# A change to a kernel

A Trainium2 kernel in raw Bass. Each change is traced through the code before it is run; then its result is given, and at the end why.

## The inputs

From the reference program:

~~~python
kernel_name = 'mk_metaformer_d2_conv_nchw128_r4_e8d652'
~~~

The reference program's inputs, by name, type and shape:

~~~text
x: float32 [8, 32, 64, 64]
L0_conv_w1_real: float32 [32, 32, 32, 32]
L0_conv_w1_imag: float32 [32, 32, 32, 32]
L0_conv_w2_real: float32 [32, 32, 32, 32]
L0_conv_w2_imag: float32 [32, 32, 32, 32]
L0_ffn_gate_w: float32 [16, 32]
L0_ffn_gate_b: float32 [16]
L0_ffn_weight1: float32 [16, 33, 128]
L0_ffn_weight2: float32 [16, 129, 32]
L1_conv_w_d: float32 [32, 32, 9]
L1_conv_b_d: float32 [32]
L1_conv_w_u: float32 [32, 32, 9]
L1_conv_b_u: float32 [32]
L1_conv_w_r: float32 [32, 32, 9]
L1_conv_b_r: float32 [32]
L1_conv_w_l: float32 [32, 32, 9]
L1_conv_b_l: float32 [32]
L1_ffn_gate_w: float32 [16, 32]
L1_ffn_gate_b: float32 [16]
L1_ffn_weight1: float32 [16, 33, 128]
L1_ffn_weight2: float32 [16, 129, 32]
~~~

## The kernel

This version passes the check below. Parts that the changes do not touch are left out, as marked.

~~~python
from contextlib import ExitStack
import numpy as np
import concourse.bass as bass
from concourse import mybir
B, C, H, W = 8, 32, 64, 64
P = 128
BL, BH = P // C, B * C // P
TOK = H * W
KY = W // 2
NE, NHID = 16, 128
Q = 4
HO = H // Q
TAPS = 9
NT = TOK // P
BANK = 512
NW = 4
WRUN = W // NW
HB, MO = B // 2, P // 2
KYC = 4
NCH = KY // KYC
X8 = H // 2 // Q
WCOLS = 2 * X8 * KYC * 2 * C
NF = BH * TOK
LN_C_EPS, LN_T_EPS = (1e-6, 1e-6), 1e-5
MASKED = -3.0e38
F32 = mybir.dt.float32
BF16 = mybir.dt.bfloat16
ALU = mybir.AluOpType
ACT = mybir.ActivationFunctionType
AX_X = mybir.AxisListType.X
def build_kernel(nc, x_in, dft, wspec, conv_w, conv_b, gate_w, gate_b, w1, w2, b2, own, out):
    with ExitStack() as ctx:
        def sb(name, shape, dt=F32):
            return ctx.enter_context(nc.sbuf_tensor(name, shape, dt))
        def sem(name):
            return ctx.enter_context(nc.semaphore(name))
        RA, RB, RCD = sb("RA", [P, NF]), sb("RB", [P, NF]), sb("RCD", [P, 2 * NF])
        RC, RD = RCD[:, 0:NF], RCD[:, NF:2 * NF]
        RE = sb("RE", [P, 3 * WCOLS])
        PS = ctx.enter_context(nc.psum_tensor("PS", [P, 8, BANK], F32))
        dft_sb = sb("dft_sb", [P, 6, P])
        centre, ident, fwd_w, fwd_h, inv_h, inv_w = (dft_sb[:, i, :] for i in range(6))
        own_sb = sb("own_sb", [P, B])
        conv_sb = sb("conv_sb", [P, 4, 3, P])
        convb_sb, negb_sb = sb("convb_sb", [P, 4]), sb("negb_sb", [P, 4])
        gate_sb = sb("gate_sb", [P, 2, BL * NE])
        proj = sb("proj", [P, 2, P + BL * NE])
        gateb_sb = sb("gateb_sb", [P, 2])
        w1_sb = sb("w1_sb", [C + 1, NE, NHID])
        w2_sb, b2_sb = sb("w2_sb", [P, 2, NE, C]), sb("b2_sb", [C, 2, NE])
        eps_sb = sb("eps_sb", [P, 2])
        sums, std, rstd = sb("sums", [P, 256]), sb("std", [P, 256]), sb("rstd", [P, 256])
        cand, top8 = sb("cand", [P, 4 * 8]), sb("top8", [P, 8])
        negmax, expsum, rsum = sb("negmax", [P, 1]), sb("expsum", [P, 1]), sb("rsum", [P, 1])
        ones = sb("ones", [1, C])
        rs_row, rs_rep = sb("rs_row", [1, P]), sb("rs_rep", [C, P])
        pooled = sb("pooled", [C + 1, B, NE])
        hid = sb("hid", [P, NE, B])
        eout = sb("eout", [C, B, NE])
        espread = sb("espread", [P, B, C])
        warm = sb("warm", [P, P], BF16)
        s_x = [sem(f"x_loaded{i}") for i in range(8)]
        s_dft, s_par = sem("dft_loaded"), sem("params_loaded")
# ... lines 64 to 67 left out
        s_gp, s_gpc = sem("gate_projected"), sem("gate_copied")
# ... lines 69 to 85 left out
        s_rt, s_rr = sem("rsum_turned"), sem("rsum_row_copied")
        s_rb, s_rp = sem("rsum_spread"), sem("rsum_rep_copied")
        s_pl, s_pc = sem("pooled_full"), sem("pooled_copied")
        s_h, s_g = sem("hidden_full"), sem("gelu_done")
        s_o, s_ob = sem("experts_full"), sem("experts_biased")
        s_ot, s_os = sem("experts_turned"), sem("experts_spread")
        s_sc, s_ad = sem("scatter_full"), sem("scatter_added")
        s_ff, s_fd = sem("follower_full"), sem("follower_drained")
        s_st, s_cv = sem("state_ready"), sem("conv_ready")
        s_row, s_arc, s_pad = sem("row_fetched"), sem("row_archived"), sem("state_zeroed")
        s_ph = [sem(f"columns_in{j}") for j in range(Q)]
        s_php = [sem(f"columns_in_pool{j}") for j in range(Q)]
        s_co = [sem(f"conv_out{i}") for i in range(NW)]
        s_cop = sem("conv_out_pool")
        s_x3, s_x3d, s_out = sem("conv_added_pool"), sem("conv_added_dve"), sem("stored")
        N_SET, N_PAR = 5, 7
        def blk(region, n):
            return region[:, n * P:(n + 1) * P]
        def banks(b0, nb):
            return PS[:, b0:b0 + nb, :].rearrange("p k c -> p (k c)")
        XB = RB[:, :].rearrange("p (s x z r q b) -> p s x z r q b", s=2, x=X8, z=2 * KYC, r=2, q=Q)
        Z = RCD[:, :].rearrange("p (c x w n) -> p c x w n", c=NCH, x=X8, w=2)
        V = RA[:, :].rearrange("p (c x a r n) -> p c x a r n", c=NCH, x=X8, a=2, r=2)
        V_of_b = RA[:, :].rearrange("p (c m b) -> p c m b", c=NCH, b=B)
        WR = RE[:, :].rearrange("p (s a x y n) -> p s a x y n", s=3, a=2, x=X8, y=KYC)
        imtmp = RE[:, 0:2 * 1024].rearrange("p (s n) -> p s n", s=2)
        square = RE[:, 2 * WCOLS:3 * WCOLS].rearrange("p (s n) -> p s n", s=2)
        LT = RD[:, 0:TOK].rearrange("p (t h n) -> p t h n", h=BH, t=NT)
        L = (RB[:, 0:TOK], RC[:, 0:TOK])
        L2, E = RD[:, 0:TOK], RD[:, TOK:2 * TOK]
        WTOK = RE[:, 0:WCOLS].rearrange("p (t n) -> p t n", t=NT)
        XW = RD.rearrange("p (i b o v) -> p i b o v", i=Q, b=B, o=HO)
        XV = RE[:, 0:NF].rearrange("p (j b o v) -> p j b o v", j=Q, b=B, o=HO)
        XF = RB[:, :].rearrange("p (v j b o) -> p (v j) b o", v=HO, j=Q, b=B)
        CO = RD.rearrange("p (k i w t o) -> p k i w t o", k=NW, i=Q, w=WRUN, t=BH)
        X3 = RA[:, :].rearrange("p (k t i w o) -> p k t i w o", k=NW, t=BH, i=Q, w=WRUN)
        state = RE[:, 2 * WCOLS + 3072:2 * WCOLS + 3072 + 4 * B * (HO + 2)].rearrange(
            "p (s b v) -> p s b v", s=4, b=B)
        rowb = RE[:, NF:NF + 4 * P].rearrange("p (s b v) -> p s b v", s=4, b=B)
        def by_run(ap, k):
            return ap.rearrange("p (o i w) -> p i w o", o=HO, i=Q)[:, :, W - WRUN * (k + 1):W - WRUN * k, :]
        G_T1 = 0
        G_LT = (8, 12)
        LN0, EX0 = (0, 16), (8, 24)
        POOL_GROUPS = (1, 3, 5)
        LNS, EXS = (0, 13), (8, 21)
        def slot(j):
            return banks(2 * (j % 4), 2)
        def wait_drained(eng, j):
            eng.wait_ge(s_da, j // 2 + 1)
            if j >= 1:
                eng.wait_ge(s_dd, (j + 1) // 2)
        def wait_one_drained(eng, j):
            eng.wait_ge(s_dd if j % 2 else s_da, j // 2 + 1)
        def turn_slot(g):
            return banks(2 * (g % 2), 2)
        def dft_slot(g):
            return banks(4 + 2 * (g % 2), 2)
        def f1_pairs(g, i):
            o = RC.rearrange("p (t k r h) -> p t h r k", t=BH, k=KY, r=2)[:, g // 4, 16 * (g % 4):16 * (g % 4) + 16]
            return [(o, i.rearrange("p (h r k) -> p h r k", r=2, k=KY))]
        def t1_pairs(j):
            g = j - G_T1
            return [(RA[:, 1024 * g:1024 * g + 1024], slot(j))]
        def xb_pairs(c, first):
            pairs = []
            for bl in (first, first + 1):
# ... lines 153 to 158 left out
        def z_bank(c, k):
            return RCD[:, 2048 * c + BANK * k:2048 * c + BANK * (k + 1)]
        def t2_pairs(c):
            pairs = []
            for bh in range(BH):
                o = RB[:, :].rearrange("p (t k b o) -> p t b k o", t=BH, k=KY, b=BL)[:, bh, :, KYC * c:KYC * c + KYC]
                i = turn_slot(c)[:, BANK * bh:BANK * (bh + 1)].rearrange("p (b y o) -> p b y o", b=BL, y=KYC)
                pairs.append((o, i))
            return pairs
        def if2_pairs(g):
            o = RD.rearrange("p (t h r k) -> p t k r h", t=BH, h=H, r=2)[:, g % 2, 8 * (g // 2):8 * (g // 2) + 8]
            return [(o, dft_slot(g).rearrange("p (k r h) -> p k r h", k=8, r=2))]
        def t3_pairs(g):
            return [(RB[:, 1024 * g:1024 * g + 1024], turn_slot(g))]
        def xw_pairs(g, i):
            i = i.rearrange("p (b o i v) -> p i b o v", b=BL, o=4, i=Q)
            return [(XW[:, k, :, 4 * (g % 4):4 * (g % 4) + 4, :].rearrange("p (b t) o v -> p t b o v", t=BH)[:, g // 4],
                     i[:, k]) for k in range(Q)]
        FED = (5, 9)
        def ln_slot(g):
            return banks(2 * (g % 4), 2)
        def lt_pair(l, j):
            g = j - G_LT[l]
            if l == 0:
                return L[0][:, 1024 * g:1024 * g + 1024], slot(j)
            return by_run(L[1], g), slot(j).rearrange("p (i w o) -> p i w o", i=Q, w=WRUN)
        def part(x, l, g):
            if l == 0:
                return x[:, 1024 * g:1024 * g + 1024]
            return x.rearrange("p (h w) -> p h w", w=W)[:, :, W - WRUN * (g + 1):W - WRUN * g]
        CW = (E, RC[:, TOK:2 * TOK])
        def centred(l, g):
            return RB[:, 1024 * (7 - g):1024 * (8 - g)] if l else RA[:, 1024 * g:1024 * g + 1024]
        def row_count(s, t):
            return 127 * (s // 2) + 63 * (s % 2) + t + 1
        def half_count(s, t, h):
            return 2 * row_count(s, t) - 1 + h
        def state_slot(s, u):
            return (u + 3 * (s % 2)) % 4
        def conv_bank(u, h):
            return PS[:, 2 * h + u % 2, 0:HB * HO].rearrange("p (b v) -> p b v", b=HB)
        def row_at(image, s, q, u):
            if s % 2:
                q, u = HO - 1 - q, Q - 1 - u
            if image is XF:
                return XF[:, bass.ds(Q * q + u, 1)].rearrange("p a b o -> p (a b) o")
            qs = bass.ds(q, 1)
            if image is XW:
                return XW[:, u, :, qs, :].rearrange("p b o v -> p b (o v)")
            return XV[:, u, :, :, qs].rearrange("p b o v -> p b (o v)")
        SRC, DST = (XW, XW, XV, XF), (XW, XW, XF, XF)
        MOVED = (5, 5, 4, 2)
        def on_pool(n, m):
            return m == 3 or (m == 2 and n % 2 == 0)
        def wait_columns(eng, j):
            share = sum(on_pool(j, i) for i in range(Q))
            eng.wait_ge(s_ph[j], 16 * (Q * len(MOVED) - share))
            eng.wait_ge(s_php[j], 16 * share)
        def move_rows(eng, n, mine, sems):
            o1 = HO - sum(MOVED[:n])
            o0 = o1 - MOVED[n]
            eng.wait_ge(s_arc, 63 + 63 - Q * o0)
            for j in range(Q):
                for i in range(Q):
                    if mine(j, i):
                        eng.dma_start(XV[C * i:C * i + C, j, :, o0:o1, :],
                                      XW[C * j:C * j + C, i, :, o0:o1, :]).then_inc(sems[j], 16)
        def move_columns(eng, v0, v1, mine, done):
            k = NW - 1 - v0 // (HO // NW)
            w0 = Q * v0 % WRUN
            eng.wait_ge(s_arc, 3 * 63 + 63 - Q * v0)
            for i in range(Q):
                for bl in range(BL):
                    if mine(i, bl):
                        eng.dma_start(CO[C * bl:C * bl + C, k, i, w0:w0 + Q * (v1 - v0)],
                                      XF[C * i:C * i + C, Q * v0:Q * v1, BH * bl:BH * bl + BH, :]
                                      ).then_inc(done, 16)
        def add_conv(eng, k, bh, done):
            eng.tensor_tensor(X3[:, k, bh], CO[:, k, :, :, bh], by_run(RC[:, TOK * bh:TOK * (bh + 1)], k),
                              ALU.add).then_inc(done, 1)
        block = ctx.enter_context(nc.Block())
        @block.sync
        def _(sp):
            for g in range(8):
                sp.dma_start(RA[:, 1024 * g:1024 * g + 1024], x_in[:, 1024 * g:1024 * g + 1024]).then_inc(s_x[g], 16)
            for c in range(2):
                sp.dma_start(RE[:, WCOLS * c:WCOLS * (c + 1)], wspec[c]).then_inc(s_wc[c], 16)
            for o, i in ((conv_sb, conv_w), (convb_sb, conv_b), (gate_sb, gate_w), (gateb_sb, gate_b),
                         (w2_sb, w2), (b2_sb, b2), (own_sb, own)):
                sp.dma_start(o[:], i).then_inc(s_par, 16)
            sp.dma_start(w1_sb[:], w1[0]).then_inc(s_w1[0], 16)
            for c in range(2, NCH):
                if c == 2:
                    sp.wait_ge(s_sum, 8)
                else:
                    sp.wait_ge(s_mix, 4 * (c - 2))
                sp.dma_start(RE[:, WCOLS * (c % 3):WCOLS * (c % 3 + 1)], wspec[c]).then_inc(s_wc[c % 3], 16)
            sp.wait_ge(s_t0, NCH)
            sp.wait_ge(s_t1, NCH)
            sp.dma_start(RC, x_in).then_inc(s_xr, 16)
            sp.wait_ge(s_h, 1)
            sp.dma_start(w1_sb[:], w1[1]).then_inc(s_w1[1], 16)
            for n in range(len(MOVED)):
                move_rows(sp, n, lambda j, i: n < len(MOVED) - 1 or not on_pool(j, i), s_ph)
            for k in range(3):
                move_columns(sp, 12 - 4 * k, 16 - 4 * k, lambda i, bl: True, s_co[k])
            move_columns(sp, 2, 4, lambda i, bl: True, s_co[3])
            move_columns(sp, 0, 2, lambda i, bl: not on_pool(i, bl), s_co[3])
            for i in range(2 * NW):
                halves = out.rearrange("p (k t a n) -> p k a t n", k=NW, t=BH, a=2)
                done = RA[:, :].rearrange("p (k t a n) -> p k a t n", k=NW, t=BH, a=2)
                sp.wait_ge(s_ad, 16 + 2 * (i + 1))
                sp.dma_start(halves[:, i // 2, i % 2], done[:, i // 2, i % 2]).then_inc(s_out, 16)
            sp.wait_ge(s_out, 16 * 2 * NW)
        @block.gpsimd
        def _(pool):
            pool.memset(RB[:, :], 0.0).then_inc(s_zero, 1)
            def squares(l):
                for g in POOL_GROUPS:
                    pool.wait_ge(s_xc, 8 * l + g + 1)
                    pool.wait_ge(s_sum, EX0[l] + g - 1)
                    xc = centred(l, g)
                    pool.tensor_tensor(square[:, 1, 0:1024], xc, xc, ALU.mult).then_inc(s_sqp, 1)
            squares(0)
            pool.memset(state, 0.0).then_inc(s_pad, 1)
            move_rows(pool, len(MOVED) - 1, on_pool, s_php)
            for k in range(NW - 1):
                pool.wait_ge(s_co[k], 16 * Q * BL)
                for bh in range(BH):
                    add_conv(pool, k, bh, s_x3)
            move_columns(pool, 0, 2, on_pool, s_cop)
            squares(1)
        @block.tensor
        def _(pe):
            def group(j, ins, rhs):
                for n, lhs in enumerate(ins):
                    if rhs is None:
                        m = pe.transpose(blk(slot(j), n), lhs, ident)
                    else:
                        m = pe.matmul(blk(slot(j), n), lhs, rhs, start=True, stop=True)
                m.then_inc(s_full, 1)
            def centre_group(ln, g):
                if ln == 0:
                    pe.wait_ge(s_x[g], 16)
                else:
                    pe.wait_ge(s_ad, 2 * g + 2 if g < 2 else 16)
                if g >= 4:
                    pe.wait_ge(s_fd, 8 * ln + g - 3)
                for n in range(8):
                    if ln == 0:
# ... lines 309 to 314 left out
            def norm_tokens(ln, follow):
                def follower(g):
                    pe.wait_ge(s_nrm, 8 * ln + g + 1)
                    follow(g).then_inc(s_ff, 1)
                if ln == 1:
                    follower(0)
                for g in range(2 * ln, 4):
                    centre_group(ln, g)
                for g in range(ln, 8):
                    follower(g)
                    if 1 <= g < 5:
                        centre_group(ln, g + 3)
            def keep_warm(bank, n):
                for _ in range(n):
                    pe.matmul(PS[:, bank, 0:P], warm[:, :], warm[:, :], start=True, stop=True)
# ... lines 330 to 332 left out
            def dft_w(g):
                for n in range(8):
                    m = pe.matmul(blk(ln_slot(g), n), blk(RD, 8 * g + n), fwd_w, start=True, stop=True)
                return m
            norm_tokens(0, dft_w)
            pe.wait_ge(s_fd, 8)
            pe.wait_ge(s_par, 16 * N_PAR)
            for l in range(2):
                m = pe.matmul(PS[:, 6 + l, 0:BL * NE], centre, gate_sb[:, l, :], start=True, stop=True)
            m.then_inc(s_gp, 1)
            for g in range(8):
                if g == 3:
                    pe.wait_ge(s_gpc, 1)
                if g >= 4:
                    wait_one_drained(pe, G_T1 + g - 4)
# ... lines 348 to 361 left out
            def mix(c):
# ... lines 363 to 365 left out
                for k in range(4):
                    if c >= 1:
                        pe.wait_ge(s_md if k < 2 else s_ma, 2 * (c - 1) + k % 2 + 1)
                    for n in range(8):
                        x, y = divmod(8 * k + n, KYC)
# ... lines 371 to 383 left out
            for c in range(NCH):
                if c == 0:
                    pe.wait_ge(s_xbd, NCH)
                    pe.wait_ge(s_xba, NCH)
                pe.wait_ge(s_md, 2 * NCH if c else 2)
                pe.wait_ge(s_ma, 2 * NCH if c else 2)
                for w, full, read in ((1, s_t1, s_tmp), (0, s_t0, s_comb)):
                    if c >= 2:
# ... lines 392 to 396 left out
            def turn(g, ins):
                for n, lhs in enumerate(ins):
                    m = pe.transpose(blk(turn_slot(g), n), lhs, ident)
                m.then_inc(s_tf, 1)
            def turn_spectrum(c):
                pe.wait_ge(s_comb, max(c + 1, NCH - 1))
                if c >= 2:
                    pe.wait_ge(s_td, c - 1)
                turn(c, [V_of_b[:, c, :, b] for b in range(B)])
            def dft_h(g):
                pe.wait_ge(s_td, 2 * (g // 2) + 2)
                if g >= 2:
                    pe.wait_ge(s_dr, g - 1)
                for n in range(8):
                    m = pe.matmul(blk(dft_slot(g), n), blk(RB, KY * (g % 2) + 8 * (g // 2) + n), inv_h,
                                  start=True, stop=True)
                m.then_inc(s_df, 1)
# ... lines 414 to 422 left out
            def turn_image(g):
                if g == 0:
                    pe.wait_ge(s_dr, 7)
                if g == 4:
                    pe.wait_ge(s_dr, 8)
                pe.wait_ge(s_td, 8 + max(g - 1, 0))
                turn(g, [blk(RD, 8 * g + n) for n in range(8)])
            def dft_w_back(g):
                pe.wait_ge(s_td, 8 + g + 1)
                if g < 2:
                    pe.wait_ge(s_dr, 7 + g)
                else:
                    pe.wait_ge(s_res, g - 1)
                for n in range(8):
                    m = pe.matmul(blk(dft_slot(g), n), blk(RB, 8 * g + n), inv_w, start=True, stop=True)
                m.then_inc(s_if1, 1)
            turn_image(0)
            turn_image(1)
            for g in range(8):
                dft_w_back(g)
                if g + 2 < 8:
                    turn_image(g + 2)
            def experts(l):
                if l == 0:
                    pe.wait_ge(s_gpc, 3)
                    pe.wait_ge(s_res, 6)
                    keep_warm(0, 16)
                    pe.wait_ge(s_res, 8)
                if l == 1:
                    pe.wait_ge(s_st, half_count(3, H - 1, 1))
                for g in range(8):
                    if l == 1:
                        if g < 6:
                            pe.wait_ge(s_x3, 2 * (g // 2) + 2)
                        else:
                            pe.wait_ge(s_x3d, g - 5)
                    if g >= 2:
                        pe.wait_ge(s_xc, 8 * l + g - 1)
                    for n in range(8):
                        t, bh = 8 * (g // 2) + n, g % 2
                        src = blk(RC, bh * NT + t) if l == 0 else blk(RA, 8 * g + n)
                        m = pe.matmul(PS[:, 4 * (g % 2) + n // 2, 192 * (n % 2):192 * (n % 2) + 192], src,
                                      proj[:, l, :], start=True, stop=True)
                    m.then_inc(s_pr, 1)
                for g in range(4):
# ... lines 468 to 473 left out
                pe.wait_ge(s_rs, l + 1)
                pe.transpose(PS[0:1, 6, 0:P], rsum[:, :], ident).then_inc(s_rt, 1)
                def pool_tokens(g):
                    pe.wait_ge(s_wtd, 4 * l + g + 1)
# ... lines 478 to 486 left out
                for g in range(4):
                    pe.wait_ge(s_ord if l else s_msk, g + 1)
                    if g >= 2:
                        pe.wait_ge(s_wtd, 4 * l + g - 1)
# ... lines 491 to 495 left out
                    if g == 1:
                        pe.wait_ge(s_rr, l + 1)
                        pe.matmul(PS[0:C, 7, 0:P], ones[:, :], rs_row[:, :], start=True, stop=True).then_inc(s_rb, 1)
                    if g >= 1:
                        pool_tokens(g - 1)
# ... lines 501 to 521 left out
                for k in range(16):
                    if k >= 4:
                        pe.wait_ge(s_ad, 16 * l + k - 3)
                    if l == 0:
                        bh, ch = divmod(k, 8)
                    else:
                        ch, bh = divmod(k, 2)
                    rhs = CW[l][:, ch * BANK:(ch + 1) * BANK]
                    pe.matmul(PS[:, 4 + k % 4, :], espread[:, BL * bh:BL * bh + BL, :].rearrange("p b o -> p (b o)"), rhs,
                              start=True, stop=True).then_inc(s_sc, 1)
                    if l == 0 and k in FED:
                        centre_group(1, FED.index(k))
            experts(0)
            def turn_rows(g):
                for n in range(8):
                    bl, hb = divmod(n, 2)
                    m = pe.transpose(blk(ln_slot(g), n), blk(RA, 8 * g + BL * hb + bl), ident)
                return m
            norm_tokens(1, turn_rows)
            pe.wait_ge(s_fd, 16)
            pe.wait_ge(s_pad, 1)
            for s in range(4):
                def step(q, u):
                    for h in range(2):
                        pe.wait_ge(s_st, half_count(s, Q * q + u - 1, h))
                        for d in range(3):
                            prev = state[:, state_slot(s, u - 1), HB * h:HB * (h + 1), d:d + HO]
                            for o in range(2):
                                m = pe.matmul(conv_bank(u, h)[MO * o:MO * (o + 1)],
                                              conv_sb[:, s, d, MO * o:MO * (o + 1)], prev,
                                              start=(d == 0), stop=(d == 2))
                        m.then_inc(s_cv, 1)
                for u in range(1, Q):
                    step(0, u)
                with pe.Fori(1, HO) as q:
                    for u in range(Q):
                        step(q, u)
            experts(1)
        @block.scalar
        def _(act):
            act.dma_start(dft_sb[:], dft).then_inc(s_dft, 16)
            def root(n, first, width, eps):
                act.wait_ge(s_sum, n + 1)
                act.activation(std[:, first:first + width], sums[:, first:first + width], ACT.Sqrt, bias=eps,
                               scale=1.0 / C).then_inc(s_std, 1)
            def norm_tokens(ln, pairs):
                def drain_follower(g):
                    act.wait_ge(s_ff, 8 * ln + g + 1)
                    for o, i in pairs(g, ln_slot(g)):
                        m = act.copy(o, i)
                    m.then_inc(s_fd, 1)
                for g in range(8):
                    if g == 4 - 2 * ln:
                        drain_follower(0)
                    if g >= 4:
                        drain_follower(g - 3)
                    act.wait_ge(s_cen, 8 * ln + g + 1)
                    if LN0[ln] + g >= 2:
                        act.wait_ge(s_sum, LN0[ln] + g - 1)
                    act.activation(square[:, g % 2, 0:1024], ln_slot(g), ACT.Square).then_inc(s_sq, 1)
                    if ln == 1 and g < 2:
                        root(LN0[1] + g, 32 * g, 32, eps_sb[:, 0:1])
                    elif g >= 1 + 2 * ln:
                        root(LN0[ln] + g - 1, 32 * (g - 1), 32, eps_sb[:, 0:1])
                root(LN0[ln] + 7, 224, 32, eps_sb[:, 0:1])
                for g in range(5, 8):
                    drain_follower(g)
            def drain(j, pairs):
                act.wait_ge(s_full, j + 1)
                for o, i in pairs(j):
                    m = act.copy(o, i)
                m.then_inc(s_da, 1)
# ... lines 594 to 607 left out
            for c in range(NCH):
                if c + 1 < NCH:
                    spread(c + 1)
                for k in (2, 3):
                    act.wait_ge(s_mix, 4 * c + k + 1)
                    act.copy(z_bank(c, k), PS[:, 4 + k, :]).then_inc(s_ma, 1)
            for c in range(NCH):
                act.wait_ge(s_t1, c + 1)
                if c >= 2:
                    act.wait_ge(s_comb, c - 1)
                act.copy(imtmp[:, c % 2, :], banks(4 * (c % 2) + 2, 2)).then_inc(s_tmp, 1)
            for first, pairs in ((0, t2_pairs), (8, t3_pairs)):
                for g in range(8):
                    act.wait_ge(s_tf, first + g + 1)
                    for o, i in pairs(g):
                        m = act.copy(o, i)
                    m.then_inc(s_td, 1)
            def experts(l):
                for g in range(8):
                    act.wait_ge(s_pr, 8 * l + g + 1)
                    xc = PS[:, 4 * (g % 2):4 * (g % 2) + 4, 0:384].rearrange("p k (j n) -> p k j n", j=2)[:, :, :, 0:P]
                    t0, bh = 8 * (g // 2), g % 2
                    raw = PS[:, 4 * (g % 2):4 * (g % 2) + 4, 0:384].rearrange("p k (j n) -> p k j n", j=2)[:, :, :, P:]
                    act.copy(LT[:, t0:t0 + 8, bh, :].rearrange("p (k j) n -> p k j n", j=2), raw)
                    if g not in POOL_GROUPS:
                        act.wait_ge(s_sum, EX0[l] + g - 1)
                        act.activation(square[:, g % 2, 0:1024].rearrange("p (k j n) -> p k j n", k=4, j=2), xc,
                                       ACT.Square).then_inc(s_sq, 1)
                    act.copy(centred(l, g).rearrange("p (k j n) -> p k j n", k=4, j=2), xc).then_inc(s_xc, 1)
                    if g >= 1:
                        root(EX0[l] + g - 1, 32 * (g - 1), 32, eps_sb[:, 1:2])
                root(EX0[l] + 7, 224, 32, eps_sb[:, 1:2])
                for j in range(G_LT[l], G_LT[l] + 4):
                    act.wait_ge(s_full, j + 1)
                    o, i = lt_pair(l, j)
                    act.activation(o, i, ACT.Identity, bias=gateb_sb[:, l:l + 1]).then_inc(s_ld, 1)
                act.wait_ge(s_nm, l + 1)
                act.activation(E, L[l], ACT.Exp, bias=negmax[:, :], accum_out=expsum[:, :]).then_inc(s_exp, 1)
                if l == 1:
                    for k in range(NW):
                        act.wait_ge(s_msk, 4 + k + 1)
                        act.copy(CW[1][:, 1024 * k:1024 * k + 1024].rearrange("p (i w o) -> p i w o", i=Q, w=WRUN),
                                 by_run(E, k)).then_inc(s_ord, 1)
                act.wait_ge(s_rt, l + 1)
                act.copy(rs_row[:, :], PS[0:1, 6, 0:P]).then_inc(s_rr, 1)
                act.wait_ge(s_rb, l + 1)
                act.copy(rs_rep[:, :], PS[0:C, 7, 0:P]).then_inc(s_rp, 1)
                act.wait_ge(s_h, l + 1)
                act.activation(hid[:, :, :].rearrange("p e b -> p (e b)"), PS[:, 6, 0:P], ACT.Gelu).then_inc(s_g, 1)
            act.wait_ge(s_par, 16 * N_PAR)
            experts(0)
            norm_tokens(1, xw_pairs)
            for s in range(4):
                def fetch(s, q, u):
                    act.activation(rowb[:, u], row_at(SRC[s], s, q, u), ACT.Identity,
                                   bias=convb_sb[:, s:s + 1]).then_inc(s_row, 1)
                def archive(q, u):
                    act.copy(row_at(DST[s], s, q, u), state[:, state_slot(s, u), :, 1:1 + HO]).then_inc(s_arc, 1)
                def step(q, u):
                    act.wait_ge(s_st, half_count(s, Q * q + u, 1))
                    fetch(s, q + (u + 2) // Q, (u + 2) % Q)
                    archive(q, u)
                def last(u):
                    act.wait_ge(s_st, half_count(s, H - Q + u, 1))
                    archive(HO - 1, u)
                if s == 0:
                    act.wait_ge(s_fd, 16)
                    fetch(s, 0, 1)
                    fetch(s, 0, 2)
                elif s == 2:
                    wait_columns(act, 0)
                    act.copy(XF[:, 0], XV[:, 0, :, :, 0])
                    for u in (1, 2):
                        wait_columns(act, u)
                        fetch(s, 0, u)
                    wait_columns(act, 3)
                for u in range(1, Q):
                    step(0, u)
                with act.Fori(1, HO - 1) as q:
                    for u in range(Q):
                        step(q, u)
                step(HO - 1, 0)
                step(HO - 1, 1)
                last(2)
                if s % 2 == 0:
                    act.wait_ge(s_arc, 63 * s + 62)
                    fetch(s + 1, 0, 1)
                last(3)
                if s % 2 == 0:
                    fetch(s + 1, 0, 2)
            experts(1)
        @block.vector
        def _(dve):
            dve.memset(eps_sb[:, 0:1], LN_C_EPS[0]).then_inc(s_set, 1)
            dve.memset(eps_sb[:, 1:2], LN_T_EPS).then_inc(s_set, 1)
            dve.memset(ones[:, :], 1.0).then_inc(s_set, 1)
            dve.memset(pooled[C:C + 1, :, :], 1.0).then_inc(s_set, 1)
            dve.memset(warm[:, :], 0.0).then_inc(s_set, 1)
            def norm_tokens(ln):
                def total(g):
                    dve.wait_ge(s_sq, LNS[ln] + g + 1)
                    dve.tensor_reduce(sums[:, 32 * g:32 * g + 32],
                                      square[:, g % 2, 0:1024].rearrange("p (a c) -> p a c", c=C), AX_X,
                                      ALU.add).then_inc(s_sum, 1)
                def norm(g):
                    r = rstd[:, 32 * g:32 * g + 32]
                    dve.wait_ge(s_std, LN0[ln] + g + 1)
                    dve.reciprocal(r, std[:, 32 * g:32 * g + 32]).then_inc(s_rec, 1)
                    dve.wait_ge(s_rec, LN0[ln] + g + 1)
                    if ln == 0:
                        m = dve.tensor_tensor(RD[:, 1024 * g:1024 * g + 1024].rearrange("p (a c) -> p a c", c=C),
                                              ln_slot(g).rearrange("p (a c) -> p a c", c=C),
                                              r.unsqueeze(2).to_broadcast([P, 32, C]), ALU.mult)
                    else:
                        for hb in range(2):
                            k = slice(BANK * hb, BANK * (hb + 1))
                            m = dve.tensor_tensor(
                                RA[:, 1024 * g:1024 * g + 1024][:, k].rearrange("p (b j c) -> p j b c", b=BL, j=Q),
                                ln_slot(g)[:, k].rearrange("p (j b c) -> p j b c", b=BL, j=Q),
                                r[:, 16 * hb:16 * hb + 16].rearrange("p (j b) -> p j b", b=BL).unsqueeze(3)
                                .to_broadcast([P, Q, BL, C]), ALU.mult)
                    m.then_inc(s_nrm, 1)
                def add_experts(first, last):
                    for k in range(first, last):
                        x2 = RC[:, BANK * k:BANK * (k + 1)]
                        dve.wait_ge(s_sc, k + 1)
                        dve.tensor_tensor(x2, PS[:, 4 + k % 4, :], x2, ALU.add).then_inc(s_ad, 1)
                if ln == 0:
                    total(0)
                    total(1)
                    norm(0)
                    total(2)
                    norm(1)
                    total(3)
                    norm(2)
                else:
                    add_experts(0, FED[0] + 1)
                    total(0)
                    add_experts(FED[0] + 1, FED[1] + 1)
                    norm(0)
                    total(1)
                    add_experts(FED[1] + 1, 16)
                    norm(1)
                    total(2)
                    total(3)
                    norm(2)
                for g in range(3, 8):
                    if g < 7:
                        total(g + 1)
                    norm(g)
            def drain(j, pairs):
                dve.wait_ge(s_full, j + 1)
                for o, i in pairs(j):
                    m = dve.tensor_copy(o, i)
                m.then_inc(s_dd, 1)
            norm_tokens(0)
            dve.wait_ge(s_gp, 1)
            dve.tensor_copy(proj[:, :, P:], PS[:, 6:8, 0:BL * NE]).then_inc(s_gpc, 1)
            for j in range(G_T1 + 1, G_T1 + 8, 2):
                drain(j, t1_pairs)
# ... lines 768 to 774 left out
                    m = dve.tensor_copy(o, i)
                m.then_inc(s_xbd, 1)
            spread(0)
            for c in range(NCH):
                if c + 1 < NCH:
                    spread(c + 1)
                for k in (0, 1):
                    dve.wait_ge(s_mix, 4 * c + k + 1)
                    dve.tensor_copy(z_bank(c, k), PS[:, 4 + k, :]).then_inc(s_md, 1)
            dve.tensor_scalar(negb_sb[:, :], convb_sb[:, :], -1.0, None, ALU.mult).then_inc(s_gpc, 1)
            dve.tensor_copy(proj[:, :, 0:P], centre.unsqueeze(1).to_broadcast([P, 2, P])).then_inc(s_gpc, 1)
            for c in range(NCH):
                dve.wait_ge(s_t0, c + 1)
                dve.wait_ge(s_tmp, c + 1)
                by_re = banks(4 * (c % 2), 2).rearrange("p (x a r n) -> p x a r n", x=X8, a=2, r=2)
                by_im = imtmp[:, c % 2, :].rearrange("p (x a r n) -> p x a r n", x=X8, a=2, r=2)
                dve.tensor_tensor(V[:, c, :, :, 0, :], by_re[:, :, :, 0, :], by_im[:, :, :, 1, :], ALU.subtract)
                dve.tensor_tensor(V[:, c, :, :, 1, :], by_re[:, :, :, 1, :], by_im[:, :, :, 0, :],
                                  ALU.add).then_inc(s_comb, 1)
# ... lines 794 to 803 left out
            def experts(l):
                def total(g):
                    if g in POOL_GROUPS:
                        dve.wait_ge(s_sqp, 3 * l + g // 2 + 1)
                    else:
                        dve.wait_ge(s_sq, EXS[l] + (g + 1) // 2 + 1)
                    dve.tensor_reduce(sums[:, 32 * g:32 * g + 32],
                                      square[:, g % 2, 0:1024].rearrange("p (a c) -> p a c", c=C), AX_X,
                                      ALU.add).then_inc(s_sum, 1)
                def scale(g):
# ... lines 814 to 819 left out
                    lt = LT[:, t0:t0 + 8, bh, :].rearrange("p t (b e) -> p t b e", e=NE)
                    dve.tensor_tensor(lt, lt, r.unsqueeze(3).to_broadcast([P, 8, BL, NE]), ALU.mult).then_inc(s_lg, 1)
                total(0)
                if l == 1:
# ... lines 824 to 838 left out
                dve.wait_ge(s_mx, l + 1)
                dve.tensor_scalar(negmax[:, :], top8[:, 0:1], -1.0, None, ALU.mult).then_inc(s_nm, 1)
                dve.match_replace(L2, top8[:, :], L[l], MASKED).then_inc(s_rep, 1)
                dve.wait_ge(s_exp, l + 1)
                dve.reciprocal(rsum[:, :], expsum[:, :]).then_inc(s_rs, 1)
                dve.wait_ge(s_rep, l + 1)
                def mask(g):
                    left, chosen = (part(x, l, g) for x in (L2, E))
                    dve.scalar_tensor_tensor(out=chosen, in0=left, scalar=MASKED / 2, in1=chosen,
                                             op0=ALU.is_le, op1=ALU.mult).then_inc(s_msk, 1)
                def weigh(g):
                    dve.wait_ge(s_wt, 4 * l + g + 1)
                    dve.tensor_tensor(WTOK[:, 8 * g:8 * g + 8, :].rearrange("p t (b e) -> p (t b) e", e=NE),
                                      banks(2 * (g % 2), 2).rearrange("p (a e) -> p a e", e=NE),
                                      rstd[:, 64 * g:64 * g + 64].unsqueeze(2).to_broadcast([P, 64, NE]),
                                      ALU.mult).then_inc(s_wtd, 1)
                mask(0)
                mask(1)
# ... lines 857 to 875 left out
                dve.tensor_tensor(eout[:, :, :].rearrange("p b e -> p e b"),
                                  PS[0:C, 7, 0:P].rearrange("p (e b) -> p e b", b=B),
                                  b2_sb[:, l, :].unsqueeze(2).to_broadcast([C, NE, B]), ALU.add).then_inc(s_ob, 1)
                dve.wait_ge(s_ot, l + 1)
                dve.scalar_tensor_tensor(out=espread[:, :, :],
                                         in0=PS[:, 4, 0:C].unsqueeze(1).to_broadcast([P, B, C]),
                                         scalar=rsum[:, :], in1=own_sb[:, :].unsqueeze(2).to_broadcast([P, B, C]),
                                         op0=ALU.mult, op1=ALU.mult).then_inc(s_os, 1)
                if l == 1:
                    for k in range(16):
                        dve.wait_ge(s_sc, 16 + k + 1)
                        run, half, bh = k // 4, k // 2 % 2, k % 2
                        x4 = RA[:, 2048 * run + 1024 * bh + BANK * half:2048 * run + 1024 * bh + BANK * (half + 1)]
                        dve.tensor_tensor(x4, PS[:, 4 + k % 4, :], x4, ALU.add).then_inc(s_ad, 1)
            experts(0)
            norm_tokens(1)
            for s in range(4):
                if s % 2 == 0:
                    if s == 0:
                        dve.wait_ge(s_pad, 1)
                        dve.wait_ge(s_fd, 16)
                    else:
                        wait_columns(dve, 0)
                    for h in range(2):
                        k = slice(HB * h, HB * (h + 1))
                        dve.tensor_copy(state[:, 0, k, 1:1 + HO], row_at(SRC[s], s, 0, 0)[:, k, :]).then_inc(s_st, 1)
                def step(q, u):
                    dve.wait_ge(s_row, 63 * s + Q * q + u)
                    for h in range(2):
                        k = slice(HB * h, HB * (h + 1))
                        dve.wait_ge(s_cv, 2 * (63 * s + Q * q + u - 1) + h + 1)
                        dve.scalar_tensor_tensor(out=state[:, state_slot(s, u), k, 1:1 + HO], in0=conv_bank(u, h),
                                                 scalar=negb_sb[:, s:s + 1], in1=rowb[:, u, k],
                                                 op0=ALU.max, op1=ALU.add).then_inc(s_st, 1)
                for u in range(1, Q):
                    step(0, u)
                with dve.Fori(1, HO) as q:
                    for u in range(Q):
                        step(q, u)
            experts(1)
def dft_tables():
    f = np.float64
    centre = np.eye(P, dtype=f) - np.kron(np.eye(BL), np.full((C, C), 1.0 / C))
    w, ky = np.arange(W), np.arange(KY)
    a = 2 * np.pi * np.outer(w, ky) / W
    fwd_w = np.kron(np.eye(2), np.concatenate([np.cos(a), -np.sin(a)], 1) / W)
    h, kx = np.arange(H), np.arange(H)
    a = 2 * np.pi * np.outer(h, kx) / H
    c, s = np.cos(a), np.sin(a)
    full = np.array([[c, -s], [s, c]]) / H
    fwd_h = full.transpose(0, 2, 3, 1).reshape(2, H, 2, Q, X8, 2)
    fwd_h = fwd_h.transpose(0, 1, 2, 3, 5, 4).reshape(P, P)
    inv = np.array([[c, s], [-s, c]])
    inv_h = inv.transpose(3, 0, 1, 2).reshape(2, Q, X8, 2, 2, H)
    inv_h = inv_h.transpose(2, 0, 3, 1, 4, 5).reshape(P, P)
    a = 2 * np.pi * np.outer(ky, w) / W
    twice = np.where(ky == 0, 1.0, 2.0)[:, None]
    inv_w = np.kron(np.eye(2), np.concatenate([twice * np.cos(a), -twice * np.sin(a)], 0))
    return np.ascontiguousarray(np.stack([centre, np.eye(P), fwd_w, fwd_h, inv_h, inv_w], 1).astype(np.float32))
def banded(w):
    m = np.zeros((Q, C, 3, Q, C), w.dtype)
    for d in range(3):
        for i in range(Q):
            for j in range(Q):
                k = Q * (d - 1) + i - j + TAPS // 2
                if 0 <= k < TAPS:
                    m[i, :, d, j, :] = w[:, :, k].T
    return m.reshape(P, 3, P)
def kernel(**inputs):
# ... lines 945 to 951 left out
    conv_b = np.stack([np.tile(a[f"L1_conv_b_{s}"], Q) for s in "durl"], 1)
# ... lines 953 to 956 left out
    gate_b = np.stack([np.tile(a[f"L{l}_ffn_gate_b"], B) for l in range(2)], 1)
# ... lines 958 to 965 left out
    args = [nc.dram_tensor(k, v.shape, F32, kind="ExternalInput").ap() for k, v in arrays.items()]
    args.append(nc.dram_tensor("out", (P, NF), F32, kind="ExternalOutput").ap())
# ... lines 968 to 973 left out
~~~

## The check

Each version is built for the chip and then run in the instruction-level simulator with its race detector on. The run must end, and the outputs must be finite and agree with the reference within bounds. A version can fail by a data race, a semaphore race, a deadlock, NaN or inf, wrong values, a read of memory that it has not written, or a refusal by the build. The simulator fills memory that was never written with NaN and refuses most reads of bytes that still belong to an earlier tile.

## Change 1, to the kernel above

~~~diff
--- before.py
+++ after.py
@@ -15,7 +15,10 @@
 BANK = 512
 NW = 4
 WRUN = W // NW
-HB, MO = B // 2, P // 2
+MO = P // 2
+CHAINS = ((0, 3), (3, 6), (6, 8))
+OC = P // 4
+SEEDS = ((0, 2), (2, 3))
 KYC = 4
 NCH = KY // KYC
 X8 = H // 2 // Q
@@ -42,7 +45,7 @@
         centre, ident, fwd_w, fwd_h, inv_h, inv_w = (dft_sb[:, i, :] for i in range(6))
         own_sb = sb("own_sb", [P, B])
         conv_sb = sb("conv_sb", [P, 4, 3, P])
-        convb_sb, negb_sb = sb("convb_sb", [P, 4]), sb("negb_sb", [P, 4])
+        convb_sb = sb("convb_sb", [P, 4])
         gate_sb = sb("gate_sb", [P, 2, BL * NE])
         proj = sb("proj", [P, 2, P + BL * NE])
         gateb_sb = sb("gateb_sb", [P, 2])
@@ -92,7 +95,8 @@
         s_sc, s_ad = sem("scatter_full"), sem("scatter_added")
         s_ff, s_fd = sem("follower_full"), sem("follower_drained")
         s_st, s_cv = sem("state_ready"), sem("conv_ready")
-        s_row, s_arc, s_pad = sem("row_fetched"), sem("row_archived"), sem("state_zeroed")
+        s_seed, s_arc, s_pad = sem("bias_in_bank"), sem("row_archived"), sem("state_zeroed")
+        s_bits = sem("banks_written")
         s_ph = [sem(f"columns_in{j}") for j in range(Q)]
         s_php = [sem(f"columns_in_pool{j}") for j in range(Q)]
         s_co = [sem(f"conv_out{i}") for i in range(NW)]
@@ -121,7 +125,6 @@
         X3 = RA[:, :].rearrange("p (k t i w o) -> p k t i w o", k=NW, t=BH, i=Q, w=WRUN)
         state = RE[:, 2 * WCOLS + 3072:2 * WCOLS + 3072 + 4 * B * (HO + 2)].rearrange(
             "p (s b v) -> p s b v", s=4, b=B)
-        rowb = RE[:, NF:NF + 4 * P].rearrange("p (s b v) -> p s b v", s=4, b=B)
         def by_run(ap, k):
             return ap.rearrange("p (o i w) -> p i w o", o=HO, i=Q)[:, :, W - WRUN * (k + 1):W - WRUN * k, :]
         G_T1 = 0
@@ -191,21 +194,26 @@
             return RB[:, 1024 * (7 - g):1024 * (8 - g)] if l else RA[:, 1024 * g:1024 * g + 1024]
         def row_count(s, t):
             return 127 * (s // 2) + 63 * (s % 2) + t + 1
-        def half_count(s, t, h):
-            return 2 * row_count(s, t) - 1 + h
+        def state_count(s, t, c):
+            return len(CHAINS) * (row_count(s, t) - 1) + c + 1
+        def seed_of(c):
+            return next(i for i, (c0, c1) in enumerate(SEEDS) if c0 <= c < c1)
         def state_slot(s, u):
             return (u + 3 * (s % 2)) % 4
-        def conv_bank(u, h):
-            return PS[:, 2 * h + u % 2, 0:HB * HO].rearrange("p (b v) -> p b v", b=HB)
+        def conv_bank(s, u, c):
+            b0, b1 = CHAINS[c]
+            return PS[:, 2 * c + (s + u + 1) % 2, 0:(b1 - b0) * HO].rearrange("p (b v) -> p b v", v=HO)
+        def archive_row(eng, s, q, u):
+            eng.wait_ge(s_st, state_count(s, Q * q + u, len(CHAINS) - 1))
+            return row_at(DST[s], s, q, u), state[:, state_slot(s, u), :, 1:1 + HO]
         def row_at(image, s, q, u):
             if s % 2:
                 q, u = HO - 1 - q, Q - 1 - u
             if image is XF:
-                return XF[:, bass.ds(Q * q + u, 1)].rearrange("p a b o -> p (a b) o")
-            qs = bass.ds(q, 1)
+                return XF[:, Q * q + u]
             if image is XW:
-                return XW[:, u, :, qs, :].rearrange("p b o v -> p b (o v)")
-            return XV[:, u, :, :, qs].rearrange("p b o v -> p b (o v)")
+                return XW[:, u, :, q, :]
+            return XV[:, u, :, :, q]
         SRC, DST = (XW, XW, XV, XF), (XW, XW, XF, XF)
         MOVED = (5, 5, 4, 2)
         def on_pool(n, m):
@@ -281,7 +289,16 @@
                     pool.tensor_tensor(square[:, 1, 0:1024], xc, xc, ALU.mult).then_inc(s_sqp, 1)
             squares(0)
             pool.memset(state, 0.0).then_inc(s_pad, 1)
-            move_rows(pool, len(MOVED) - 1, on_pool, s_php)
+            def archive(s, q, u):
+                o, i = archive_row(pool, s, q, u)
+                pool.tensor_copy(o, i).then_inc(s_arc, 1)
+            for s in range(3):
+                if s == 2:
+                    move_rows(pool, len(MOVED) - 1, on_pool, s_php)
+                    wait_columns(pool, 0)
+                    pool.tensor_copy(XF[:, 0], XV[:, 0, :, :, 0])
+                for r in range(1, H):
+                    archive(s, r // Q, r % Q)
             for k in range(NW - 1):
                 pool.wait_ge(s_co[k], 16 * Q * BL)
                 for bh in range(BH):
@@ -444,12 +461,12 @@
                     turn_image(g + 2)
             def experts(l):
                 if l == 0:
-                    pe.wait_ge(s_gpc, 3)
+                    pe.wait_ge(s_gpc, 2)
                     pe.wait_ge(s_res, 6)
                     keep_warm(0, 16)
                     pe.wait_ge(s_res, 8)
                 if l == 1:
-                    pe.wait_ge(s_st, half_count(3, H - 1, 1))
+                    pe.wait_ge(s_st, state_count(3, H - 1, len(CHAINS) - 1))
                 for g in range(8):
                     if l == 1:
                         if g < 6:
@@ -540,16 +557,20 @@
             norm_tokens(1, turn_rows)
             pe.wait_ge(s_fd, 16)
             pe.wait_ge(s_pad, 1)
+            for bank in range(2 * len(CHAINS)):
+                m = pe.matmul(PS[:, bank, 0:P], warm[:, :], warm[:, :], start=True, stop=True)
+            m.then_inc(s_bits, 1)
             for s in range(4):
                 def step(q, u):
-                    for h in range(2):
-                        pe.wait_ge(s_st, half_count(s, Q * q + u - 1, h))
+                    for c, (b0, b1) in enumerate(CHAINS):
+                        if c == SEEDS[seed_of(c)][0]:
+                            pe.wait_ge(s_seed, len(SEEDS) * (63 * s + Q * q + u - 1) + seed_of(c) + 1)
+                        pe.wait_ge(s_st, state_count(s, Q * q + u - 1, c))
                         for d in range(3):
-                            prev = state[:, state_slot(s, u - 1), HB * h:HB * (h + 1), d:d + HO]
-                            for o in range(2):
-                                m = pe.matmul(conv_bank(u, h)[MO * o:MO * (o + 1)],
-                                              conv_sb[:, s, d, MO * o:MO * (o + 1)], prev,
-                                              start=(d == 0), stop=(d == 2))
+                            prev = state[:, state_slot(s, u - 1), b0:b1, d:d + HO]
+                            for o in range(0, P, OC):
+                                m = pe.matmul(conv_bank(s, u, c)[o:o + OC], conv_sb[:, s, d, o:o + OC], prev,
+                                              start=False, stop=(d == 2), skip_group_check=True)
                         m.then_inc(s_cv, 1)
                 for u in range(1, Q):
                     step(0, u)
@@ -657,44 +678,26 @@
             act.wait_ge(s_par, 16 * N_PAR)
             experts(0)
             norm_tokens(1, xw_pairs)
+            def seed(s, u, i):
+                c0, c1 = SEEDS[i]
+                n = (CHAINS[c0][1] - CHAINS[c0][0]) * HO
+                banks_of = PS[:, 2 * c0 + (s + u + 1) % 2:2 * c1:2, 0:n]
+                act.copy(banks_of, convb_sb[:, s:s + 1].unsqueeze(2).to_broadcast([P, c1 - c0, n])).then_inc(s_seed, 1)
+            act.wait_ge(s_bits, 1)
+            for u in (1, 2):
+                for i in range(len(SEEDS)):
+                    seed(0, u, i)
             for s in range(4):
-                def fetch(s, q, u):
-                    act.activation(rowb[:, u], row_at(SRC[s], s, q, u), ACT.Identity,
-                                   bias=convb_sb[:, s:s + 1]).then_inc(s_row, 1)
-                def archive(q, u):
-                    act.copy(row_at(DST[s], s, q, u), state[:, state_slot(s, u), :, 1:1 + HO]).then_inc(s_arc, 1)
-                def step(q, u):
-                    act.wait_ge(s_st, half_count(s, Q * q + u, 1))
-                    fetch(s, q + (u + 2) // Q, (u + 2) % Q)
-                    archive(q, u)
-                def last(u):
-                    act.wait_ge(s_st, half_count(s, H - Q + u, 1))
-                    archive(HO - 1, u)
-                if s == 0:
-                    act.wait_ge(s_fd, 16)
-                    fetch(s, 0, 1)
-                    fetch(s, 0, 2)
-                elif s == 2:
-                    wait_columns(act, 0)
-                    act.copy(XF[:, 0], XV[:, 0, :, :, 0])
-                    for u in (1, 2):
-                        wait_columns(act, u)
-                        fetch(s, 0, u)
-                    wait_columns(act, 3)
-                for u in range(1, Q):
-                    step(0, u)
-                with act.Fori(1, HO - 1) as q:
-                    for u in range(Q):
-                        step(q, u)
-                step(HO - 1, 0)
-                step(HO - 1, 1)
-                last(2)
-                if s % 2 == 0:
-                    act.wait_ge(s_arc, 63 * s + 62)
-                    fetch(s + 1, 0, 1)
-                last(3)
-                if s % 2 == 0:
-                    fetch(s + 1, 0, 2)
+                def step(q, u, after):
+                    if after < 4:
+                        for i, (c0, c1) in enumerate(SEEDS):
+                            act.wait_ge(s_st, state_count(s, Q * q + u, c1 - 1))
+                            seed(after, u if after == s else u - 1, i)
+                    if s == 3:
+                        o, i = archive_row(act, s, q, u)
+                        act.copy(o, i).then_inc(s_arc, 1)
+                for r in range(1, H):
+                    step(r // Q, r % Q, s if r < H - 2 else s + 1)
             experts(1)
         @block.vector
         def _(dve):
@@ -781,7 +784,6 @@
                 for k in (0, 1):
                     dve.wait_ge(s_mix, 4 * c + k + 1)
                     dve.tensor_copy(z_bank(c, k), PS[:, 4 + k, :]).then_inc(s_md, 1)
-            dve.tensor_scalar(negb_sb[:, :], convb_sb[:, :], -1.0, None, ALU.mult).then_inc(s_gpc, 1)
             dve.tensor_copy(proj[:, :, 0:P], centre.unsqueeze(1).to_broadcast([P, 2, P])).then_inc(s_gpc, 1)
             for c in range(NCH):
                 dve.wait_ge(s_t0, c + 1)
@@ -896,22 +898,22 @@
                         dve.wait_ge(s_fd, 16)
                     else:
                         wait_columns(dve, 0)
-                    for h in range(2):
-                        k = slice(HB * h, HB * (h + 1))
-                        dve.tensor_copy(state[:, 0, k, 1:1 + HO], row_at(SRC[s], s, 0, 0)[:, k, :]).then_inc(s_st, 1)
+                    for b0, b1 in CHAINS:
+                        dve.tensor_copy(state[:, 0, b0:b1, 1:1 + HO], row_at(SRC[s], s, 0, 0)[:, b0:b1, :]).then_inc(s_st, 1)
+                else:
+                    dve.wait_ge(s_arc, 63 * (s - 1) + 62)
                 def step(q, u):
-                    dve.wait_ge(s_row, 63 * s + Q * q + u)
-                    for h in range(2):
-                        k = slice(HB * h, HB * (h + 1))
-                        dve.wait_ge(s_cv, 2 * (63 * s + Q * q + u - 1) + h + 1)
-                        dve.scalar_tensor_tensor(out=state[:, state_slot(s, u), k, 1:1 + HO], in0=conv_bank(u, h),
-                                                 scalar=negb_sb[:, s:s + 1], in1=rowb[:, u, k],
+                    if 63 * s + Q * q + u > Q:
+                        dve.wait_ge(s_arc, 63 * s + Q * q + u - Q)
+                    for c, (b0, b1) in enumerate(CHAINS):
+                        dve.wait_ge(s_cv, len(CHAINS) * (63 * s + Q * q + u - 1) + c + 1)
+                        dve.scalar_tensor_tensor(out=state[:, state_slot(s, u), b0:b1, 1:1 + HO], in0=conv_bank(s, u, c),
+                                                 scalar=0.0, in1=row_at(SRC[s], s, q, u)[:, b0:b1, :],
                                                  op0=ALU.max, op1=ALU.add).then_inc(s_st, 1)
-                for u in range(1, Q):
-                    step(0, u)
-                with dve.Fori(1, HO) as q:
-                    for u in range(Q):
-                        step(q, u)
+                for r in range(1, H):
+                    if s == 2 and r < Q:
+                        wait_columns(dve, r)
+                    step(r // Q, r % Q)
             experts(1)
 def dft_tables():
     f = np.float64
~~~

### Trace

1. Hunks in diff order.
 - Constants: `HB` goes; `CHAINS` splits the batch 3/3/2, `OC` = 32, `SEEDS` groups chains {0,1} and {2}.
 - `negb_sb`, `rowb` and `s_row` go; `s_seed` and `s_bits` come.
 - Helpers: `half_count` becomes `state_count`, `conv_bank(s,u,c)` uses banks 0 to 5, `archive_row` is new, and `row_at` takes plain integers.
 - Pool: archives scans 0 to 2, incrementing `s_arc`, and copies `XF[:, 0]`.
 - PE: `s_gpc` target 2; six warm matmuls; convolutions with `start=False` in 32-column pieces.
 - ACT: seeds banks with the bias; archives scan 3 only, also on `s_arc`.
 - DVE: `negb_sb` line gone; relu against 0.0 reading the image directly; waits on `s_arc`; loops unrolled.

2. Arithmetic: before, max(conv, -b) + (x + b); now max(b + conv, 0) + x. These are equal. `in0` is PSUM and `in1` SBUF, so only one PSUM tensor input is present.

3. Does `start=False` add onto the seed? The six matmuls write `PS[:, bank, 0:P]` with `start=True`, setting bits in columns 0 to 127 on all partitions. Chains need 48, 48 and 32 columns. The Trainium skill's PSUM page says ScalarE writes leave the bits alone and a matmul without the first flag adds where the bit is set. No later `start=True` hits banks 0 to 5 before the scans end. The sum is bias plus the three matmuls over `d`.

4. Who else holds banks 0 to 5 at the warm matmuls? `pe.wait_ge(s_fd, 16)` precedes them, after all follower drains, and each follower was issued after DVE's `s_nrm`. ACT's first seeds wait `s_bits` 1. Closed.

5. Bank rotation. Scan 0 row 1 has parity (0+1+1)%2 = 0, row 2 parity 1, row 63 parity 0. Scan 1 row 1 has parity 1. Alternation carries across scans. Slice for seed 0 at parity 1 is `1:4:2`, banks 1 and 3; seed 1 is `5:6:2`, bank 5. Shapes [P,2,48] and [P,1,32] match the broadcasts.

6. Seed counts. Initial seeds give 4. Row r of scan 0 then seeds row r+2; rows 62 and 63 seed rows 1 and 2 of the next scan, with parities equal to the bank just read. PE at (s,r) waits 2(63s+r-1)+1 for chain 0 and +2 for chain 2: row 1 asks 1 and 2, row 2 asks 3 and 4, scan 1 row 1 asks 127 and 128. The producer order matches. Chain 1 rides on chain 0's wait, whose one instruction fills both banks. In scan 3, rows 62 and 63 have `after` 4 and seed nothing: 252 pairs for 252 rows.

7. Could ACT overwrite a bank DVE still reads? `act.wait_ge(s_st, state_count(s, Q*q+u, c1-1))` holds it until that group's last DVE read has finished. The PE wait on `s_st` for row t-1 chain c concerns the other parity. No bank is shared at once.

8. State counts: 3 per row. Scan 0 row 63 ends at 192, scan 1 row 0 is the same row; scan 2 row 0 has `row_count` 128, so its chains are 382 to 384, after 381. DVE alone increments `s_st`. PE's register `q` enters only linear expressions; `row_at` is now called only from unrolled loops.

9. `s_gpc`: gate copy and centre copy leave two increments; PE's target is 2. Closed.

10. Removed waits. ACT's `s_fd` wait went with the fetch; DVE still waits `s_fd` 16 before scan 0. ACT's column waits went too; DVE now has `wait_columns(dve, r)` for r = 0 to 3, and Pool waits for column 0 before its copy. Rows r ≥ 4 reuse columns 0 to 3.

11. In-place images. Scan 0 archive of row r into XW waits for the third chain of r, after DVE's read of that row. Scan 1 row 1 reads original row 62, and DVE waits `s_arc` 62. Scan 2 archives to XF while reading XV. Pool's own wait of 126 in `move_rows` follows its 126 archives, so no cycle forms.

12. Slot reuse in scans 0 to 2. Global row n waits `s_arc` n-4. Row 5 asks 1 and rewrites slot 1, held by row 1. Row 4 rewrites slot 0, whose row 0 is not archived. Scan 2 row 0 rewrites slot 0, and its columns needed `s_arc` 126. Only Pool increments here, so each count names one copy.

13. At scan 3, the incrementing engine changes. Pool makes increments 1 to 189; `act.copy(o, i).then_inc(s_arc, 1)` makes the rest. Is Pool's 189th, the copy of scan 2 row 63, ordered before ACT's first? ACT's scan 3 row 1 copy waits `state_count(3, 1, 2)`. DVE reaches that after `dve.wait_ge(s_arc, 63 * (s - 1) + 62)`, which is 188, and row 1's wait of 186. PE's and ACT's seed waits concern `s_st`, `s_seed` and `s_bits` only. Nothing asks for 189 before ACT can increment.

14. Which wait depends on it? Scan 3 row 4 waits 189+4-4 = 189. That can be met by Pool's 189th, or by 188 from Pool plus ACT's row 1. Row 4 writes `state_slot(3,0)` = 3, and scan 2 row 63 sat in `state_slot(2,3)` = 3, which Pool's last archive reads. If the second case happens, DVE overwrites slot 3 beneath Pool's read.

15. Does another line close it? Rows 2 and 3 wait 187 and 188. SP's first scan 3 `move_columns` waits 189+63-48 = 204, with the same mixture: ACT row 16 could stand in for Pool's XF row 63, which that DMA reads. The old code had every `s_arc` increment on ACT's one queue. The Trainium skill says engines have separate instruction streams and meet only through semaphores, so Pool's lag is not bounded.

16. Remaining items: the last total of 252 needs all copies, so no hang. `XF[:, 0]` has no increment, but later Pool copies to the same partitions follow it in the queue, and scan 3 reads it at row 63 only. Pool touches SBUF only. Parts of `experts` are left out and not relied on.

17. Forecast: arithmetic, seeds, banks and counts agree. The fault is that `s_arc` has two unordered producers at the scan 2 to 3 handover, so the wait for 189 can be met by different increments. The slot 3 overwrite is its consequence and depends on timing, since Pool usually has about a row's time in hand; the ambiguous wait exists on every schedule. A semaphore race is the expected first report.

Verdict before the run: it fails with a semaphore race (chance of passing: 27 in 100).

### Result

The version failed with a semaphore race.

~~~text
SemaphoreRace: DVE (I-8188) waits for semaphore $179 row_archived >= 189, which can be met by Pool (I-645) (incremented it to 189) and also by Activation (I-5970) (incremented it to 190), Activation (I-5976) (incremented it to 191): on hardware the wait may pass after either.
~~~

## Trying a fix

Steps 13 to 15 found this: scan 3 row 4 on DVE waits for `s_arc` 189 to reuse slot 3. Pool's 189th increment should meet it, but Activation's row 1 and row 2 copies, shown as 190 and 191, are not ordered after that increment.

~~~diff
--- before.py
+++ after.py
@@ -697,4 +697,6 @@
                         o, i = archive_row(act, s, q, u)
                         act.copy(o, i).then_inc(s_arc, 1)
+                if s == 3:
+                    act.wait_ge(s_arc, 3 * 63)
                 for r in range(1, H):
                     step(r // Q, r % Q, s if r < H - 2 else s + 1)
~~~

ACT's first scan 3 archive now follows all 189 Pool increments, so waits for 189 and for SP's 204 name one set of copies. Pool's last copy needs only scan 2 row 63, whose seeds ACT issued earlier, so no cycle forms. No count changes. A second fault in the bank seeding, the unsignalled `XF[:, 0]` copy or the left-out parts could still show; the known handover fault should be gone. Chance of passing: 80 in 100.

The patched version passed the check.

The pass confirms the handover at 189, and no second fault showed; the patched version was not run on a chip. The patch cures the fault: ACT's scan 3 increments come after its own wait for Pool's 189. It gives up the overlap of Pool's last copy with ACT's scan 3 row 1 copy and with the seeds for row 3, which stand behind the wait too. Waits for 204 and up are covered by the same line, so no other place needs mending.

## Why change 1 failed

The rule is that of a wait for at least a count: an increment that it does not count is safe when it is ordered after the wait or after the increments that the wait counts. It comes from the check and its message.

A chip could be harmed (not run): with 188 plus one ACT increment, DVE could overwrite the state slot before or while Pool reads it. Before the change ACT alone incremented `s_arc`, from one in-order queue.

The trace in hindsight. Steps 13 to 15 decided it and hold. Step 11's "reads original row 62" is right of the row's place but false of its content: `DST[0]` is `XW`, so that row holds scan 0's archived result, which is why 62 archives are awaited. Step 17's "about a row's time in hand" is a guess and too small: DVE rows 1, 2 and 3 lie between the 188 wait and row 4's write. The message settles the ambiguity at 189; the overwrite and the early DMA read were not seen in the run. The patched version has neither. No verdict rested on left-out lines.

To carry over. When part of a counted archive moves to another engine but keeps the same semaphore, check each wait that counts increments of the first engine: every increment of the second engine that it does not count is safe when it is ordered after those that it counts, or after the wait itself. One wait that puts the first engine's last increment before the second engine's first is enough for all of them; a semaphore of its own for the second engine, with the waits split to match, also serves.
